# A change to a kernel

A Trainium2 kernel in Tile for eight cores. Each change is traced through the code before it is run; then its result is given, and at the end why.

## The inputs

From the reference program:

~~~python
kernel_name = 'mk_macaron_d2_jaxref_r8_098385'
~~~

The reference program's inputs, by name, type and shape, before any split over the cores:

~~~text
L0_attn_Z_in: bfloat16 [4, 256, 256]
L0_attn_A_l: bfloat16 [32, 32]
L0_attn_r_l: bfloat16 [1]
L0_attn_B_l: bfloat16 [32, 32]
L0_attn_C_l: bfloat16 [32, 32]
L0_ffn_rn_pre1: bfloat16 [256]
L0_ffn_rn_pre2: bfloat16 [256]
L0_ffn_rn_post1: bfloat16 [256]
L0_ffn_rn_post2: bfloat16 [256]
L0_ffn_rn_post: bfloat16 [256]
L0_ffn_w_gate: bfloat16 [256, 1024]
L0_ffn_w_up: bfloat16 [256, 1024]
L0_ffn_w_down: bfloat16 [1024, 256]
L0_ffn_router_w: bfloat16 [256, 8]
L0_ffn_router_scale: bfloat16 [256]
L0_ffn_per_expert_scale: bfloat16 [8]
L0_ffn_we_gate: bfloat16 [8, 256, 128]
L0_ffn_we_up: bfloat16 [8, 256, 128]
L0_ffn_we_down: bfloat16 [8, 128, 256]
L1_attn_w_dkv: bfloat16 [128, 256]
L1_attn_w_q: bfloat16 [256, 256]
L1_attn_w_uk: bfloat16 [256, 128]
L1_attn_w_uv: bfloat16 [256, 128]
L1_attn_w_o: bfloat16 [256, 256]
L1_ffn_wg: bfloat16 [256, 8]
L1_ffn_w1: bfloat16 [8, 128, 256]
L1_ffn_w2: bfloat16 [8, 256, 128]
~~~

## The kernel

This version passes the check below.

~~~python
import numpy as np
from concourse import mybir
import concourse.bass as bass
from concourse.libnrt import (
    PhysicalAddress,
    get_dma_mask_from_physical,
    logical_to_physical_core_id,
)
BF = mybir.dt.bfloat16
FH = mybir.dt.float16
F32 = mybir.dt.float32
ALU = mybir.AluOpType
ACT = mybir.ActivationFunctionType
AX = mybir.AxisListType
POOL = mybir.EngineType.Pool
ENG = {mybir.EngineType.PE, mybir.EngineType.Activation, mybir.EngineType.DVE, mybir.EngineType.Pool}
NEG = -30000.0
RT = (1.0 + 1e-6) ** -0.5
def input_shard_spec():
    return {"L0_attn_Z_in": (("core_a", "core_b"), "hbm", None)}
def _route(arm, target):
    phys = logical_to_physical_core_id(target, arm.node_id_4)
    pa = PhysicalAddress.from_phys(phys, node_id=arm.node_id_4)
    mask = get_dma_mask_from_physical(arm.pa.phys, pa.phys)
    return dict(pid=pa.pnc, routing_id=pa.rid, dma_engine_mask=mask), bin(mask).count("1")
def _count(arm, source, target):
    a, b = (logical_to_physical_core_id(k, arm.node_id_4) for k in (source, target))
    return bin(get_dma_mask_from_physical(a, b)).count("1")
def kernel(tc, ins, outs):
    nc = tc.nc
    V, S, G, PE = nc.vector, nc.scalar, nc.gpsimd, nc.tensor
    out = outs[0]
    groups = [list(range(8))]
    pcol = np.zeros((8, 128, 4), np.float32)
    for k in range(8):
        half = k % 2
        pcol[k, :, 0] = 1.0
        if half == 0:
            pcol[k, :32, 0] = 0.0
        pcol[k, :, 1] = 1.0 - half
        pcol[k, :, 2] = half
    pcol_d = nc.inline_tensor(pcol, name="pcol_d")
    eps_row = np.zeros((2, 385), np.float16)
    eps_row[:, 0:128] = 1.0
    eps_row[0, 384] = 0.016
    eps_row[1, 384] = 0.016 - np.float64(eps_row[0, 384])
    eps_d = nc.inline_tensor(eps_row, name="eps_d")
    ident_d = nc.inline_tensor(np.eye(128, dtype=np.float16), name="ident_d")
    qi, ki = np.meshgrid(np.arange(128), np.arange(128), indexing="ij")
    own = np.where(ki <= qi, (ki - qi) / 16.0, NEG)
    own_d = nc.inline_tensor(np.stack([own, own.T], 1).astype(np.float16), name="own_d")
    rem = [np.full((128, 128), NEG), (ki - qi - 128) / 16.0]
    rem_d = nc.inline_tensor(np.stack([np.stack([rem[k % 2], rem[k % 2].T], 1) for k in range(8)]).astype(np.float16),
                             name="rem_d")
    with (
        tc.sbuf_pool(name="w", bufs=1) as W,
        tc.sbuf_pool(name="a", bufs=2) as A,
        tc.sbuf_pool(name="st", bufs=2) as ST,
        tc.psum_pool(name="ps", bufs=8) as PS,
        tc.manual_schedule(engines=ENG),
    ):
        def ps(shape, dtype=F32):
            return PS.tile(shape, dtype, tag="ps", name="ps")
        xb = W.tile([128, 256], BF, name="xb")
        wg = W.tile([128, 2, 1024], BF, name="wg")
        wu = W.tile([128, 2, 1024], BF, name="wu")
        eg = W.tile([128, 8, 2, 128], BF, name="eg")
        eu = W.tile([128, 8, 2, 128], BF, name="eu")
        wd = W.tile([128, 8, 256], BF, name="wd")
        ed = W.tile([128, 8, 256], BF, name="ed")
        ident = W.tile([128, 128], FH, name="ident")
        rn = W.tile([128, 3, 2], BF, name="rn")
        rwb = W.tile([128, 2, 8], BF, name="rwb")
        pesb = W.tile([128, 8], BF, name="pesb")
        post = W.tile([128, 3, 256], BF, name="post")
        pc = W.tile([128, 4], F32, name="pc")
        abc = W.tile([32, 3, 32], BF, name="abc")
        rl = W.tile([128, 1], BF, name="rl")
        w1n = W.tile([128, 8, 256], BF, name="w1n")
        w2n = W.tile([128, 8, 2, 128], BF, name="w2n")
        wgr = W.tile([128, 2, 8], BF, name="wgr")
        wqn = W.tile([128, 2, 256], BF, name="wqn")
        won = W.tile([128, 2, 256], BF, name="won")
        wdkvn = W.tile([128, 256], BF, name="wdkvn")
        wukn = W.tile([128, 2, 128], BF, name="wukn")
        wuvn = W.tile([128, 2, 128], BF, name="wuvn")
        bias = W.tile([128, 2, 2, 128], FH, name="bias")
        epsr = W.tile([2, 385], FH, name="epsr")
        def vec(k):
            return ins["L0_ffn_" + k].rearrange("(p j) -> p j", j=2)
        dma = nc.sync.dma_start
        dma(out=xb[:], in_=ins["L0_attn_Z_in"].rearrange("a s d -> (a s) d"))
        dma(out=wg[:], in_=ins["L0_ffn_w_gate"].rearrange("(p j) n -> p j n", j=2))
        dma(out=ident[:], in_=ident_d[:])
        dma(out=rn[:, 0, :], in_=vec("rn_pre1"))
        dma(out=wu[:], in_=ins["L0_ffn_w_up"].rearrange("(p j) n -> p j n", j=2))
        dma(out=rn[:, 1, :], in_=vec("rn_pre2"))
        dma(out=rn[:, 2, :], in_=vec("router_scale"))
        dma(out=rwb[:], in_=ins["L0_ffn_router_w"].rearrange("(p j) e -> p j e", j=2))
        dma(out=epsr[:], in_=eps_d[:])
        dma(out=pesb[:], in_=ins["L0_ffn_per_expert_scale"][:].partition_broadcast(128))
        dma(out=eg[:], in_=ins["L0_ffn_we_gate"].rearrange("e (p j) m -> p e j m", j=2))
        dma(out=eu[:], in_=ins["L0_ffn_we_up"].rearrange("e (p j) m -> p e j m", j=2))
        dma(out=wd[:], in_=ins["L0_ffn_w_down"].rearrange("(c p) n -> p c n", p=128))
        for b in range(2):
            dma(out=ed[:, 4 * b:4 * b + 4], in_=ins["L0_ffn_we_down"][4 * b:4 * b + 4].rearrange("e m h -> m e h"))
        for i, k in enumerate(("rn_post1", "rn_post2", "rn_post")):
            dma(out=post[:, i, :], in_=ins["L0_ffn_" + k][:].partition_broadcast(128))
        for i, k in enumerate(("A_l", "B_l", "C_l")):
            dma(out=abc[:, i, :], in_=ins["L0_attn_" + k][:, :])
        dma(out=rl[:], in_=ins["L0_attn_r_l"][:].partition_broadcast(128))
        pid = nc.sync.partition_id()
        dma(out=pc[:], in_=pcol_d[bass.ds(pid, 1), :, :].rearrange("o p c -> (o p) c"))
        dma(out=w1n[:], in_=ins["L1_ffn_w1"].rearrange("e h d -> h e d"))
        dma(out=w2n[:], in_=ins["L1_ffn_w2"].rearrange("e (p j) h -> p e j h", j=2))
        dma(out=wqn[:], in_=ins["L1_attn_w_q"].rearrange("(c p) d -> p c d", p=128))
        dma(out=won[:], in_=ins["L1_attn_w_o"].rearrange("(c p) d -> p c d", p=128))
        dma(out=wdkvn[:], in_=ins["L1_attn_w_dkv"][:, :])
        dma(out=wukn[:], in_=ins["L1_attn_w_uk"].rearrange("(c p) k -> p c k", p=128))
        dma(out=wuvn[:], in_=ins["L1_attn_w_uv"].rearrange("(c p) k -> p c k", p=128))
        dma(out=wgr[:], in_=ins["L1_ffn_wg"].rearrange("(c p) e -> p c e", p=128))
        dma(out=bias[:, 0], in_=own_d[:])
        dma(out=bias[:, 1], in_=rem_d[bass.ds(pid, 1), :, :, :].rearrange("o p v t -> (o p) v t"))
        fz = W.tile([128, 512], BF, name="fz")
        V.memset(fz[:], 0.0)
        cpow = W.tile([128, 2], F32, name="cpow")
        G.memset(cpow[:], -0.5)
        o = W.tile([128, 257], F32, name="o")
        G.memset(o[:, 256:257], 0.016)
        er = W.tile([1, 640], BF, name="er")
        G.memset(er[:], 0.0)
        G.memset(er[:, 127:128], 1.0)
        G.memset(er[:, 639:640], -1e30)
        gt = W.tile([64, 64], FH, name="gt")
        G.memset(gt[:], 0.0)
        negm = W.tile([128, 2, 4, 64], FH, name="negm")
        vas = [W.tile([128, 16, 17], FH, name=f"va{s}") for s in range(2)]
        zs = W.tile([64, 256], FH, name="zs")
        ckr = W.tile([128, 128], FH, name="ckr")
        every = W.tile([128, 8, 256], BF, name="every")
        dummy = W.tile([128, 2], F32, name="dummy")
        S.activation(out=dummy[:, 0:1], in_=fz[:, 0:1], func=ACT.Gelu_apprx_tanh)
        def fill(n, cols=512):
            if n:
                p = ps([128, 512])
                for _ in range(n):
                    PE.matmul(p[:, 0:cols], lhsT=fz[:, 0:128], rhs=fz[:, 0:cols], start=True, stop=True)
        fill(8)
        rnf = W.tile([128, 3, 2], F32, name="rnf")
        rwf = W.tile([128, 2, 8], F32, name="rwf")
        rwh = W.tile([128, 2, 2, 8], FH, name="rwh")
        pesh = W.tile([128, 8], F32, name="pesh")
        posth = W.tile([128, 256], F32, name="posth")
        def rsq(i, eps, name, e=G):
            o = ST.tile([128, 1], F32, name=name)
            u = ST.tile([128, 1], F32, name="u")
            e.tensor_scalar(out=u[:], in0=i, scalar1=eps, scalar2=None, op0=ALU.add)
            G.tensor_tensor(out=o[:], in0=u[:], in1=cpow[:, 0:1], op=ALU.pow)
            return o
        def copy(e, out, in_):
            if e is S:
                S.copy(out=out, in_=in_)
            else:
                V.tensor_copy(out=out, in_=in_)
        def stats(x):
            s6 = ST.tile([128, 6], F32, name="s6")
            V.bn_stats(out=s6[:], in_=x)
            mv = ST.tile([128, 2], F32, name="mv")
            V.bn_aggr(out=mv[:], in_=s6[:])
            return mv
        def normed(x, eps):
            mv = stats(x)
            rs = rsq(mv[:, 1:2], eps, "rs", V)
            z = A.tile([128, 256], FH, name="z")
            V.tensor_scalar(out=z[:], in0=x, scalar1=mv[:, 0:1], scalar2=rs[:], op0=ALU.subtract, op1=ALU.mult)
            return z
        def ffn0(x, first, hook1=lambda: None, hook2=lambda: None):
            mv = stats(x)
            rs = rsq(mv[:, 1:2], 1e-11 / (1.0 + 1e-6), "rs", V)
            y = A.tile([128, 256], FH, name="y")
            V.tensor_scalar(out=y[:], in0=x, scalar1=mv[:, 0:1], scalar2=rs[:], op0=ALU.subtract, op1=ALU.mult)
            if first:
                V.tensor_scalar(out=rnf[:, 0], in0=rn[:, 0], scalar1=RT, scalar2=None, op0=ALU.mult)
            yp = ps([128, 2, 128], FH)
            yv = y[:].rearrange("t (p j) -> t j p", j=2)
            for j in range(2):
                PE.transpose(yp[:, j, :], yv[:, j, :], ident[:])
            y1 = A.tile([128, 2, 128], FH, name="y1")
            y2 = A.tile([128, 2, 128], FH, name="y2")
            yr = A.tile([128, 2, 128], FH, name="yr")
            V.tensor_scalar(out=y1[:, 0, :], in0=yp[:, 0, :], scalar1=rnf[:, 0, 0:1], scalar2=None, op0=ALU.mult)
            V.tensor_scalar(out=y1[:, 1, :], in0=yp[:, 1, :], scalar1=rnf[:, 0, 1:2], scalar2=None, op0=ALU.mult)
            S.copy(out=yr[:], in_=yp[:])
            if first:
                V.tensor_scalar(out=rnf[:, 1:3], in0=rn[:, 1:3], scalar1=RT, scalar2=None, op0=ALU.mult)
            for j in range(2):
                V.tensor_scalar(out=y2[:, j, :], in0=yp[:, j, :], scalar1=rnf[:, 1, j:j + 1], scalar2=None, op0=ALU.mult)
            if first:
                for j in range(2):
                    V.tensor_scalar(out=rwf[:, j, :], in0=rwb[:, j, :], scalar1=rnf[:, 2, j:j + 1], scalar2=0.0625,
                                    op0=ALU.mult, op1=ALU.mult)
                V.tensor_copy(out=rwh[:, 0], in_=rwf[:])
                V.tensor_tensor(out=rwh[:, 1], in0=rwf[:], in1=rwh[:, 0], op=ALU.subtract)
                V.tensor_scalar(out=pesh[:], in0=pesb[:], scalar1=0.5, scalar2=None, op0=ALU.mult)
            def half(b, w, y):
                p = ps([128, 4, 128])
                for i in range(4):
                    for j in range(2):
                        PE.matmul(p[:, i, :], lhsT=w(4 * b + i, j), rhs=y[:, j, :], start=(j == 0), stop=(j == 1))
                return p
            def gelu(p):
                g = A.tile([128, 4, 128], FH, name="g")
                S.activation(out=g[:], in_=p[:], func=ACT.Gelu_apprx_tanh)
                return g
            h = A.tile([128, 8, 128], FH, name="h")
            hm = A.tile([128, 8, 128], FH, name="hm")
            affb = A.tile([128, 8, 128], FH, name="affb")
            dg, du = (lambda n, j: wg[:, j, n * 128:(n + 1) * 128]), (lambda n, j: wu[:, j, n * 128:(n + 1) * 128])
            mg, mu = (lambda n, j: eg[:, n, j, :]), (lambda n, j: eu[:, n, j, :])
            lg = ps([128, 8])
            def router():
                for i, (j, hl) in enumerate(((0, 0), (0, 1), (1, 0), (1, 1))):
                    PE.matmul(lg[:], lhsT=yr[:, j, :], rhs=rwh[:, hl, j, :], start=(i == 0), stop=(i == 3))
            pg0, pu0 = half(0, dg, y1), half(0, du, y1)
            if not first:
                router()
            pg1, pu1 = half(1, dg, y1), half(1, du, y1)
            if first:
                router()
            g0 = gelu(pg0)
            top = ST.tile([128, 8], F32, name="top")
            V.max(out=top[:], in_=lg[:])
            hb = ST.tile([128, 1], F32, name="hb")
            V.tensor_scalar(out=hb[:], in0=top[:, 0:1], scalar1=top[:, 1:2], scalar2=-0.5, op0=ALU.add, op1=ALU.mult)
            V.tensor_tensor(out=h[:, 0:4, :], in0=pu0[:], in1=g0[:], op=ALU.mult)
            th = ST.tile([128, 8], F32, name="th")
            S.activation(out=th[:], in_=lg[:], func=ACT.Tanh, bias=hb[:], scale=1.0)
            mk = ST.tile([128, 8], F32, name="mk")
            V.scalar_tensor_tensor(out=mk[:], in0=lg[:], scalar=top[:, 1:2], in1=pesh[:], op0=ALU.is_ge, op1=ALU.mult)
            aff = ST.tile([128, 8], FH, name="aff")
            V.scalar_tensor_tensor(out=aff[:], in0=th[:], scalar=1.0, in1=mk[:], op0=ALU.add, op1=ALU.mult)
            g1 = gelu(pg1)
            V.tensor_tensor(out=h[:, 4:8, :], in0=pu1[:], in1=g1[:], op=ALU.mult)
            xc = A.tile([128, 256], F32, name="xc0")
            G.tensor_scalar(out=xc[:], in0=x, scalar1=mv[:, 0:1], scalar2=None, op0=ALU.subtract)
            ve = ST.tile([128, 1], F32, name="ve")
            G.tensor_scalar(out=ve[:], in0=mv[:, 1:2], scalar1=1e-5, scalar2=None, op0=ALU.add)
            if first:
                G.memset(wqt[:], 0.0)
                G.memset(wukt[:], 0.0)
                for s in range(2):
                    G.memset(vas[s][:, :, 16:17], 1.0)
                G.memset(negm[:], 0.0)
            def spread(b, e):
                pa = ps([128, 4, 128])
                for i in range(4):
                    PE.matmul(pa[:, i, :], lhsT=aff[:, 4 * b + i:4 * b + i + 1].to_broadcast([128, 128]), rhs=ident[:],
                              start=True, stop=True)
                copy(e, affb[:, 4 * b:4 * b + 4, :], pa[:])
            pgs = [half(0, mg, y2)]
            gs = [gelu(pgs[0])]
            if first:
                pgs.append(half(1, mg, y2))
            spread(0, V)
            spread(1, S)
            if not first:
                pgs.append(half(1, mg, y2))
            gs.append(gelu(pgs[1]))
            for b in range(2):
                ga = A.tile([128, 4, 128], FH, name="ga")
                V.tensor_tensor(out=ga[:], in0=gs[b][:], in1=affb[:, 4 * b:4 * b + 4, :], op=ALU.mult)
                pu = half(b, mu, y2)
                V.tensor_tensor(out=hm[:, 4 * b:4 * b + 4, :], in0=pu[:], in1=ga[:], op=ALU.mult)
            junk = A.tile([128, 257], F32, name="junk")
            junkv = A.tile([128, 256], F32, name="junkv")
            def square(p, n):
                s = ST.tile([128, 1], F32, name="ss" + n)
                S.activation(out=junk[:, 0:p.shape[1]], in_=p, func=ACT.Square, scale=0.0625,
                             accum_out=s[:])
                return s
            pd = ps([128, 256])
            for i in range(8):
                PE.matmul(pd[:], lhsT=h[:, i, :], rhs=wd[:, i, :], start=(i == 0), stop=(i == 7))
            sd = square(pd[:], "d")
            if first:
                S.activation(out=posth[:], in_=post[:, 2, :], func=ACT.Copy, scale=0.5)
            rd = rsq(sd[:], 1e-6, "rrd")
            t1 = A.tile([128, 256], F32, name="t1")
            V.scalar_tensor_tensor(out=t1[:], in0=pd[:], scalar=rd[:], in1=post[:, 0, :], op0=ALU.mult, op1=ALU.mult)
            pm = ps([128, 257])
            PE.matmul(pm[:], lhsT=epsr[:, 0:128], rhs=epsr[:, 128:385], start=True, stop=False)
            for i in range(8):
                PE.matmul(pm[:, 0:256], lhsT=hm[:, i, :], rhs=ed[:, i, :], start=False, stop=(i == 7))
            sm = square(pm[:], "m")
            rm = ST.tile([128, 1], F32, name="rm")
            G.tensor_tensor(out=rm[:], in0=sm[:], in1=cpow[:, 0:1], op=ALU.pow)
            t2 = A.tile([128, 256], F32, name="t2")
            hook1()
            V.tensor_tensor(out=t2[:], in0=pm[:, 0:256], in1=post[:, 1, :], op=ALU.mult)
            V.scalar_tensor_tensor(out=o[:, 0:256], in0=t2[:], scalar=rm[:], in1=t1[:], op0=ALU.mult, op1=ALU.add)
            so = square(o[:], "o")
            ro = ST.tile([128, 1], F32, name="ro")
            G.tensor_tensor(out=ro[:], in0=so[:], in1=cpow[:, 0:1], op=ALU.pow)
            op = A.tile([128, 256], F32, name="op")
            sop = ST.tile([128, 1], F32, name="sop")
            V.scalar_tensor_tensor(out=op[:], in0=o[:, 0:256], scalar=1.0, in1=posth[:], op0=ALU.mult, op1=ALU.mult,
                                   accum_out=sop[:])
            sq = square(op[:], "q")
            nmo = ST.tile([128, 1], F32, name="nmo")
            V.tensor_scalar(out=nmo[:], in0=sop[:], scalar1=-1.0 / 256, scalar2=None, op0=ALU.mult)
            xo = A.tile([128, 256], F32, name="xo")
            def whole():
                V.scalar_tensor_tensor(out=xo[:], in0=op[:], scalar=ro[:], in1=x, op0=ALU.mult, op1=ALU.add)
            cov = ST.tile([128, 1], F32, name="cov")
            nvo = ST.tile([128, 1], F32, name="nvo")
            def spreads():
                V.scalar_tensor_tensor(out=junkv[:], in0=xc[:], scalar=2.0 / 256, in1=op[:], op0=ALU.mult, op1=ALU.mult,
                                       accum_out=cov[:])
                V.scalar_tensor_tensor(out=nvo[:], in0=nmo[:], scalar=nmo[:], in1=sq[:], op0=ALU.mult, op1=ALU.subtract)
            def rscale():
                w = ST.tile([128, 1], F32, name="w")
                V.scalar_tensor_tensor(out=w[:], in0=nvo[:], scalar=ro[:], in1=cov[:], op0=ALU.mult, op1=ALU.subtract)
                v = ST.tile([128, 1], F32, name="v")
                V.scalar_tensor_tensor(out=v[:], in0=w[:], scalar=ro[:], in1=ve[:], op0=ALU.mult, op1=ALU.subtract,
                                       reverse1=True)
                vp = ST.tile([128, 1], F32, name="vp")
                V.tensor_scalar(out=vp[:], in0=v[:], scalar1=1e-5, scalar2=None, op0=ALU.max)
                rs = ST.tile([128, 1], F32, name="rs")
                G.tensor_tensor(out=rs[:], in0=vp[:], in1=cpow[:, 0:1], op=ALU.pow)
                return rs
            if first:
                spreads()
                rs = rscale()
                whole()
                mo = ST.tile([128, 1], F32, name="mo")
                V.scalar_tensor_tensor(out=mo[:], in0=nmo[:], scalar=ro[:], in1=mv[:, 0:1], op0=ALU.mult, op1=ALU.subtract,
                                       reverse1=True)
                z = A.tile([128, 256], FH, name="z")
                V.tensor_scalar(out=z[:], in0=xo[:], scalar1=mo[:], scalar2=rs[:], op0=ALU.subtract, op1=ALU.mult)
                return xo, z
            opc = A.tile([128, 256], F32, name="opc")
            V.tensor_scalar(out=opc[:], in0=op[:], scalar1=nmo[:], scalar2=None, op0=ALU.add)
            xoc = A.tile([128, 256], FH, name="xoc")
            V.scalar_tensor_tensor(out=xoc[:], in0=opc[:], scalar=ro[:], in1=xc[:], op0=ALU.mult, op1=ALU.add)
            def late_scale():
                spreads()
                return rscale()
            return xo, xoc, whole, late_scale
        identb = W.tile([128, 128], BF, name="identb")
        w1t = W.tile([128, 2, 8, 128], BF, name="w1t")
        w2t = W.tile([128, 8, 2, 128], BF, name="w2t")
        wqt = W.tile([128, 2, 4, 128], BF, name="wqt")
        wot = W.tile([128, 2, 256], BF, name="wot")
        wdkvt = W.tile([128, 2, 128], BF, name="wdkvt")
        wukt = W.tile([128, 4, 128], BF, name="wukt")
        wuvt = W.tile([128, 256], BF, name="wuvt")
        def tw1(c):
            p = ps([128, 8, 128], BF)
            for e in range(8):
                PE.transpose(p[:, e, :], w1n[:, e, c * 128:(c + 1) * 128], identb[:])
            return lambda e: copy(e, w1t[:, c], p[:])
        def tw2(b):
            p = ps([128, 4, 2, 128], BF)
            for e in range(4):
                for j in range(2):
                    PE.transpose(p[:, e, j, :], w2n[:, 4 * b + e, j, :], identb[:])
            return lambda e: copy(e, w2t[:, 4 * b:4 * b + 4], p[:])
        def twq():
            p = ps([128, 2, 2, 128], BF)
            for c in range(2):
                for oc in range(2):
                    PE.transpose(p[:, c, oc, :], wqn[:, oc, c * 128:(c + 1) * 128], identb[:])
            def evac():
                for c in range(2):
                    S.activation(out=wqt[:, c].rearrange("d g (i r) -> d (g i) r", r=32)[:, :, 0:16],
                                 in_=p[:, c].rearrange("d o (h r) -> d (o h) r", r=16), func=ACT.Copy, scale=0.25)
            return evac
        def two():
            p = ps([128, 2, 2, 128], BF)
            for c in range(2):
                for oc in range(2):
                    PE.transpose(p[:, c, oc, :], won[:, oc, c * 128:(c + 1) * 128], identb[:])
            return lambda e: copy(e, wot[:], p[:].rearrange("d c o q -> d c (o q)"))
        def tkv():
            p = ps([128, 6, 128], BF)
            for c in range(2):
                PE.transpose(p[:, c, :], wdkvn[:, c * 128:(c + 1) * 128], identb[:])
                PE.transpose(p[:, 2 + c, :], wukn[:, c, :], identb[:])
                PE.transpose(p[:, 4 + c, :], wuvn[:, c, :], identb[:])
            def evac(e):
                copy(e, wdkvt[:], p[:, 0:2, :])
                copy(e, wukt[:].rearrange("d g (i r) -> d (g i) r", r=32)[:, :, 0:16],
                     p[:, 2:4, :].rearrange("d o (h r) -> d (o h) r", r=16))
                copy(e, wuvt[:], p[:, 4:6, :].rearrange("d o q -> d (o q)"))
            return evac
        ccx = tc.collective(replica_groups=groups, shared_outs=[zs[32:64, :]], sems=1, stream="x")
        cx = ccx.__enter__()
        c2 = W.tile([32, 2, 32], BF, name="c2")
        mt = W.tile([128, 128], FH, name="mt")
        rd_ = W.tile([128, 1], F32, name="rdm")
        kb = W.tile([128, 1], F32, name="kb")
        late = []
        def consts():
            for i in range(2):
                V.tensor_copy(out=c2[:, i, :], in_=abc[:, 2, :])
            V.tensor_copy(out=identb[:], in_=ident[:])
            gtp = ps([64, 32])
            PE.matmul(gtp[:], lhsT=c2[:].rearrange("k a b -> k (a b)"), rhs=abc[:, 1, :], start=True, stop=True)
            atp = ps([32, 32], BF)
            PE.transpose(atp[:], abc[:, 0, :], identb[0:32, 0:32])
            fill(8)
            late.extend((gtp, atp, tw1(0), tw1(1), tw2(0), tw2(1)))
        x1, z = ffn0(xb[:], True, consts)
        gtp, atp, e10, e11, e20, e21 = late
        V.tensor_copy(out=zs[0:32, :], in_=z[0:32, :])
        xz = A.tile([128, 256], F32, name="xz")
        n = 0
        for arm in tc.SwitchCoreId([POOL], n=128):
            to, n = _route(arm, arm.logical ^ 1)
            cx.remote_dma(zs[32:64, :], z[0:32, :], remote_sem=cx.sems[0], **to)
        V.tensor_reduce(out=kb[:], in_=ident[:, 16:128:32], axis=AX.X, op=ALU.add)
        cx.wait_inc(cx.sems[0], n, acquire=[zs[32:64, :]])
        ccx.__exit__(None, None, None)
        cck = tc.collective(replica_groups=groups, shared_outs=[ckr[:]], sems=1, stream="kv")
        ck_ = cck.__enter__()
        V.tensor_scalar(out=gt[0:32, 0:32], in0=gtp[0:32, :], scalar1=pc[0:32, 1:2], scalar2=None, op0=ALU.mult)
        V.tensor_scalar(out=gt[32:64, 32:64], in0=gtp[32:64, :], scalar1=pc[32:64, 2:3], scalar2=None, op0=ALU.mult)
        V.tensor_tensor(out=rd_[:], in0=rl[:], in1=pc[:, 0:1], op=ALU.mult)
        V.tensor_scalar(out=mt[:], in0=ident[:], scalar1=rd_[:], scalar2=None, op0=ALU.mult)
        V.scalar_tensor_tensor(out=mt[0:32, 0:32], in0=atp[:], scalar=pc[0:32, 1:2], in1=mt[0:32, 0:32],
                               op0=ALU.mult, op1=ALU.add)
        G.tensor_tensor(out=xz[:], in0=x1[:], in1=z[:], op=ALU.add)
        zmp = ps([128, 2, 128])
        for c in range(2):
            PE.matmul(zmp[:, c, :], lhsT=z[:, c * 128:(c + 1) * 128], rhs=mt[:], start=True, stop=True)
        zm = A.tile([128, 2, 128], FH, name="zm")
        e10(S)
        S.copy(out=zm[:], in_=zmp[:])
        e11(V)
        sp = [ps([128, 256]) for _ in range(2)]
        PE.matmul(sp[1][:], lhsT=er[:, 0:128], rhs=er[:, 384:640], start=True, stop=False)
        gxp = ps([64, 256])
        PE.matmul(gxp[:], lhsT=gt[:], rhs=zs[:], start=True, stop=True)
        gx = A.tile([64, 256], FH, name="gx")
        V.tensor_copy(out=gx[:], in_=gxp[:])
        PE.matmul(sp[0][:], lhsT=zs[:, 0:128], rhs=gx[:], start=True, stop=True)
        PE.matmul(sp[1][:], lhsT=zs[:, 128:256], rhs=gx[:], start=False, stop=True)
        att = A.tile([128, 2, 256], FH, name="att")
        S.activation(out=att[:, 0, :], in_=sp[0][:], func=ACT.Relu)
        V.tensor_scalar(out=att[:, 1, :], in0=sp[1][:], scalar1=0.0, scalar2=None, op0=ALU.max)
        e20(S)
        yp = ps([128, 256])
        for c in range(2):
            PE.matmul(yp[:], lhsT=zm[:, c, :], rhs=att[:, c, :], start=(c == 0), stop=(c == 1))
        x2 = A.tile([128, 256], F32, name="x2")
        V.tensor_tensor(out=x2[:], in0=yp[:], in1=xz[:], op=ALU.add)
        e21(S)
        eq = twq()
        eq()
        eo = two()
        ek = tkv()
        ek(S)
        fill(3)
        x3, xoc, whole, rscale = ffn0(x2[:], False, lambda: eo(V))
        S.activation(out=dummy[:, 1:2], in_=fz[:, 0:1], func=ACT.Exp)
        fill(11)
        def ffn1(x, xc, xo, rscale, extra):
            banks = [ps([128, 4, 128]), ps([128, 2, 128]), ps([128, 2, 128])]
            for p in banks:
                c = p.shape[1] * 128
                PE.matmul(p[:].rearrange("h e t -> h (e t)"), lhsT=fz[:, 0:128], rhs=fz[:, 0:c], start=True, stop=False)
            xp = ps([128, 2, 128], FH)
            for c in range(2):
                PE.transpose(xp[:, c, :], xc[:, c * 128:(c + 1) * 128], ident[:])
            xt = A.tile([128, 2, 128], FH, name="xt")
            V.tensor_copy(out=xt[:], in_=xp[:])
            lg = ps([128, 8])
            for c in range(2):
                PE.matmul(lg[:], lhsT=xt[:, c, :], rhs=wgr[:, c, :], start=(c == 0), stop=(c == 1))
            top = ST.tile([128, 8], F32, name="top")
            V.max(out=top[:], in_=lg[:])
            mb = ST.tile([128, 8], BF, name="mb")
            V.tensor_scalar(out=mb[:], in0=lg[:], scalar1=top[:, 3:4], scalar2=-1e30, op0=ALU.is_lt, op1=ALU.mult)
            rs = rscale()
            rh = ST.tile([128, 1], F32, name="rh")
            G.tensor_scalar(out=rh[:], in0=rs[:], scalar1=0.5, scalar2=None, op0=ALU.mult)
            h = A.tile([128, 8, 128], FH, name="h")
            where = [(banks[0], e) for e in range(4)] + [(banks[1], 0), (banks[1], 1), (banks[2], 0), (banks[2], 1)]
            for b in range(2):
                for e in range(4 * b, 4 * b + 4):
                    p, i = where[e]
                    for c in range(2):
                        PE.matmul(p[:, i, :], lhsT=w1t[:, c, e, :], rhs=xt[:, c, :], start=False, stop=False)
                for e in range(4 * b, 4 * b + 4):
                    p, i = where[e]
                    PE.matmul(p[:, i, :], lhsT=mb[:, e:e + 1].to_broadcast([128, 128]), rhs=identb[:],
                              start=False, stop=(i == p.shape[1] - 1))
            S.activation(out=h[:, 0:4, :], in_=banks[0][:], func=ACT.Relu)
            V.tensor_scalar(out=h[:, 4:6, :], in0=banks[1][:], scalar1=0.0, scalar2=None, op0=ALU.max)
            S.activation(out=h[:, 6:8, :], in_=banks[2][:], func=ACT.Relu)
            extra()
            po = ps([128, 2, 128])
            for e in range(8):
                PE.matmul(po[:].rearrange("t j p -> t (j p)"), lhsT=h[:, e, :], rhs=w2t[:, e].rearrange("h j p -> h (j p)"),
                          start=(e == 0), stop=(e == 7))
            V.scalar_tensor_tensor(out=xo.rearrange("t (p j) -> t j p", j=2), in0=po[:], scalar=rh[:],
                                   in1=x.rearrange("t (p j) -> t j p", j=2), op0=ALU.mult, op1=ALU.add)
        x4 = A.tile([128, 256], F32, name="x4")
        ffn1(x3[:], xoc, x4[:], rscale, whole)
        def masked(s, v):
            p = ps([128, 4, 128])
            PE.matmul(p[:], lhsT=ident[:], rhs=bias[:, s, v, :].unsqueeze(1).to_broadcast([128, 4, 128]),
                      start=True, stop=False)
            return p
        p0 = [masked(0, 0) for _ in range(3)]
        fill(3)
        z = normed(x4[:], 1e-5)
        xp = ps([128, 2, 128], FH)
        for c in range(2):
            PE.transpose(xp[:, c, :], z[:, c * 128:(c + 1) * 128], ident[:])
        zt = A.tile([128, 2, 128], FH, name="xt")
        V.tensor_copy(out=zt[:], in_=xp[:])
        ckp = ps([128, 128])
        for c in range(2):
            PE.matmul(ckp[:], lhsT=wdkvt[:, c, :], rhs=zt[:, c, :], start=(c == 0), stop=(c == 1))
        qp = [ps([128, 2, 128]) for _ in range(2)]
        for g in range(4):
            for c in range(2):
                PE.matmul(qp[g // 2][:, g % 2, :], lhsT=wqt[:, c, g, :], rhs=zt[:, c, :], start=(c == 0), stop=(c == 1))
        ck = W.tile([128, 128], FH, name="ck")
        V.tensor_copy(out=ck[:], in_=ckp[:])
        qt = W.tile([128, 4, 128], FH, name="qt")
        kts = [W.tile([128, 4, 128], FH, name=f"kt{s}") for s in range(2)]
        kp = [ps([128, 2, 128]) for _ in range(2)]
        for g in range(4):
            PE.matmul(kp[g // 2][:, g % 2, :], lhsT=wukt[:, g, :], rhs=ck[:], start=True, stop=True)
        p0.append(masked(0, 0))
        S.copy(out=qt[:, 0:2, :], in_=qp[0][:])
        V.tensor_copy(out=qt[:, 2:4, :], in_=qp[1][:])
        V.tensor_scalar(out=kts[0][:, 0:2, :], in0=kp[0][:], scalar1=kb[:], scalar2=None, op0=ALU.add)
        S.activation(out=kts[0][:, 2:4, :], in_=kp[1][:], func=ACT.Identity, bias=kb[:])
        for arm in tc.SwitchCoreId([POOL], n=128):
            to, n = _route(arm, arm.logical ^ 1)
            ck_.remote_dma(ckr[:], ck[:], remote_sem=ck_.sems[0], **to)
        ck_.wait_inc(ck_.sems[0], n, acquire=[ckr[:]])
        cck.__exit__(None, None, None)
        cco = tc.collective(replica_groups=groups, shared_outs=[every[:, 1:8, :]], sems=1, stream="out")
        co = cco.__enter__()
        nmx = [W.tile([128, 16], F32, name=f"nmx{s}") for s in range(2)]
        def scores(p, s, tiles, kq):
            for g in range(4):
                for i in tiles:
                    r = slice(32 * i, 32 * i + 32)
                    a, b = (kts[s], kq) if kq is not qt else (kq, kts[s])
                    PE.matmul(p[i][:, g, :], lhsT=a[r, g, :], rhs=b[r, g, :], start=False, stop=(g == 3))
        def rowmax(p, s, i):
            V.tensor_reduce(out=nmx[s][:, 4 * i:4 * i + 4], in_=p[i][:], axis=AX.X, op=ALU.max, negate=True)
        scores(p0, 0, range(4), qt)
        for i in range(4):
            rowmax(p0, 0, i)
        vp = ps([128, 16, 16])
        PE.matmul(vp[:].rearrange("t h r -> t (h r)"), lhsT=ck[:], rhs=wuvt[:], start=True, stop=True)
        S.copy(out=vas[0][:, :, 0:16], in_=vp[:])
        p1 = {0: masked(1, 0)}
        kp = ps([128, 4, 128])
        for g in range(4):
            PE.matmul(kp[:, g, :], lhsT=wukt[:, g, :], rhs=ckr[:], start=True, stop=True)
        S.activation(out=kts[1][:], in_=kp[:], func=ACT.Identity, bias=kb[:])
        vp = ps([128, 16, 16])
        PE.matmul(vp[:].rearrange("t h r -> t (h r)"), lhsT=ckr[:], rhs=wuvt[:], start=True, stop=True)
        p1 = [p1[0], masked(1, 0)]
        scores(p1, 1, (0, 1), qt)
        qs = []
        for k in range(2):
            r = slice(64 * k, 64 * k + 64)
            p = ps([128, 4, 128])
            PE.matmul(p[r], lhsT=fz[:, 0:64], rhs=fz[:].rearrange("p (g t) -> p g t", g=4), start=True, stop=False)
            for g in range(4):
                for c in range(2):
                    PE.matmul(p[r, g, :], lhsT=wqt[:, c, g, r], rhs=zt[:, c, :], start=False, stop=False)
            qs.append(p)
            if k == 0:
                p1 += [masked(1, 0) for _ in range(2)]
                scores(p1, 1, (2, 3), qt)
        S.copy(out=vas[1][:, :, 0:16], in_=vp[:])
        qt2 = W.tile([128, 4, 128], FH, name="qt2")
        pts = [W.tile([128, 16, 128], FH, name=f"pt{s}") for s in range(2)]
        pb = {}
        for k in range(2):
            two_ = (2 * k, 2 * k + 1)
            for i in two_:
                rowmax(p1, 1, i)
            for s, i in ((0, two_[0]), (0, two_[1]), (1, two_[0]), (1, two_[1])):
                pb[s, i] = masked(s, 1)
            V.tensor_tensor(out=negm[:, k].rearrange("q g (i r) -> q i g r", r=32)[:, :, :, 16],
                            in0=nmx[1][:, 8 * k:8 * k + 8].rearrange("q (i g) -> q i g", i=2),
                            in1=nmx[0][:, 8 * k:8 * k + 8].rearrange("q (i g) -> q i g", i=2), op=ALU.min)
            r = slice(64 * k, 64 * k + 64)
            for g in range(4):
                PE.matmul(qs[k][r, g, :], lhsT=negm[:, k, g, :], rhs=ident[:], start=False, stop=(g == 3))
            copy((S, V)[k], qt2[r], qs[k][r])
            for s in range(2):
                scores({i: pb[s, i] for i in two_}, s, two_, qt2)
            for s, i in ((0, two_[0]), (0, two_[1]), (1, two_[0]), (1, two_[1])):
                S.activation(out=pts[s][:, 4 * i:4 * i + 4, :], in_=pb[s, i][:], func=ACT.Exp)
        ov = ps([128, 4, 4, 17])
        rc = ST.tile([128, 4, 4], F32, name="rc")
        ao = A.tile([128, 256], FH, name="ao")
        aov = ao[:].rearrange("q (g i r) -> q g i r", i=4, r=16)
        for i in range(4):
            if i < 3:
                fill(2)
            for g in range(4):
                for s in range(2):
                    PE.matmul(ov[:, g, i, :], lhsT=pts[s][:, 4 * i + g, :], rhs=vas[s][:, 4 * g + i, :],
                              start=(s == 0), stop=(s == 1))
            V.reciprocal(out=rc[:, :, i], in_=ov[:, :, i, 16])
            V.tensor_tensor(out=aov[:, :, i, :], in0=ov[:, :, i, 0:16],
                            in1=rc[:, :, i].unsqueeze(2).to_broadcast([128, 4, 16]), op=ALU.mult)
        aop = ps([128, 2, 128], FH)
        for c in range(2):
            PE.transpose(aop[:, c, :], ao[:, c * 128:(c + 1) * 128], ident[:])
        aot = A.tile([128, 2, 128], FH, name="aot")
        V.tensor_copy(out=aot[:], in_=aop[:])
        op_ = ps([128, 256])
        for c in range(2):
            PE.matmul(op_[:], lhsT=aot[:, c, :], rhs=wot[:, c, :], start=(c == 0), stop=(c == 1))
        x5 = A.tile([128, 256], F32, name="x5")
        V.tensor_tensor(out=x5[:], in0=op_[:], in1=x4[:], op=ALU.add)
        mv = stats(x5[:])
        xc = A.tile([128, 256], FH, name="xc")
        V.tensor_scalar(out=xc[:], in0=x5[:], scalar1=mv[:, 0:1], scalar2=None, op0=ALU.subtract)
        fill(4)
        fin = every[:, 0, :]
        ffn1(x5[:], xc, fin, lambda: rsq(mv[:, 1:2], 1e-5, "rs"), lambda: None)
        for arm in tc.SwitchCoreId([POOL, mybir.EngineType.SP], n=128):
            r = arm.logical % 8
            base = arm.logical - r
            if r:
                to, _ = _route(arm, base)
                co.remote_dma(every[:, r, :], fin, remote_sem=co.sems[0], **to)
            else:
                co.wait_entry_barrier(synchronizes=[every[:, 1:8, :]])
                n = sum(_count(arm, base + q, base) for q in range(1, 8))
                co.wait_inc(co.sems[0], n, acquire=[every[:, 1:8, :]])
                nc.sync.dma_start(out=out.rearrange("a (h p) d -> p (a h) d", p=128), in_=every[:])
        cco.__exit__(None, None, None)
~~~

## The check

Each version is built for the chip and then run in the instruction-level simulator with its race detector on. The run must end, and the outputs must be finite and agree with the reference within bounds. A version can fail by a data race, a semaphore race, a deadlock, NaN or inf, wrong values, a read of memory that it has not written, or a refusal by the build. The simulator fills memory that was never written with NaN and refuses most reads of bytes that still belong to an earlier tile. Tile gives a tile its slot at its first write; tiles of one tag take their slots in the order in which the code first writes them, while other ready work may be reordered; a deadlock over slots is found when the kernel is built.

## Change 1, to the kernel above

~~~diff
--- before.py
+++ after.py
@@ -47,20 +47,26 @@
     eps_d = nc.inline_tensor(eps_row, name="eps_d")
     ident_d = nc.inline_tensor(np.eye(128, dtype=np.float16), name="ident_d")
     qi, ki = np.meshgrid(np.arange(128), np.arange(128), indexing="ij")
-    own = np.where(ki <= qi, (ki - qi) / 16.0, NEG)
+    own = np.where(ki <= qi, ki / 16.0, NEG)
     own_d = nc.inline_tensor(np.stack([own, own.T], 1).astype(np.float16), name="own_d")
-    rem = [np.full((128, 128), NEG), (ki - qi - 128) / 16.0]
-    rem_d = nc.inline_tensor(np.stack([np.stack([rem[k % 2], rem[k % 2].T], 1) for k in range(8)]).astype(np.float16),
-                             name="rem_d")
+    crow = np.zeros((8, 640), np.float16)
+    crow[:, 17:128:32] = 1.0
+    crow[0::2, 128:] = NEG
+    crow[1::2, 128:] = np.tile((np.arange(128) - 128) / 16.0, 4)
+    crow_d = nc.inline_tensor(crow, name="crow_d")
     with (
         tc.sbuf_pool(name="w", bufs=1) as W,
         tc.sbuf_pool(name="a", bufs=2) as A,
         tc.sbuf_pool(name="st", bufs=2) as ST,
-        tc.psum_pool(name="ps", bufs=8) as PS,
+        tc.psum_pool(name="ps", bufs=1) as PS,
         tc.manual_schedule(engines=ENG),
     ):
-        def ps(shape, dtype=F32):
-            return PS.tile(shape, dtype, tag="ps", name="ps")
+        turn = [0]
+        def ps(shape, dtype=F32, bank=None):
+            if bank is None:
+                bank = turn[0] % 8
+                turn[0] += 1
+            return PS.tile(shape, dtype, tag=f"ps{bank}", name="ps")
         xb = W.tile([128, 256], BF, name="xb")
         wg = W.tile([128, 2, 1024], BF, name="wg")
         wu = W.tile([128, 2, 1024], BF, name="wu")
@@ -84,7 +90,8 @@
         wdkvn = W.tile([128, 256], BF, name="wdkvn")
         wukn = W.tile([128, 2, 128], BF, name="wukn")
         wuvn = W.tile([128, 2, 128], BF, name="wuvn")
-        bias = W.tile([128, 2, 2, 128], FH, name="bias")
+        bias = W.tile([128, 2, 128], FH, name="bias")
+        crow_t = W.tile([1, 640], FH, name="crow_t")
         epsr = W.tile([2, 385], FH, name="epsr")
         def vec(k):
             return ins["L0_ffn_" + k].rearrange("(p j) -> p j", j=2)
@@ -106,21 +113,21 @@
             dma(out=ed[:, 4 * b:4 * b + 4], in_=ins["L0_ffn_we_down"][4 * b:4 * b + 4].rearrange("e m h -> m e h"))
         for i, k in enumerate(("rn_post1", "rn_post2", "rn_post")):
             dma(out=post[:, i, :], in_=ins["L0_ffn_" + k][:].partition_broadcast(128))
+        dma(out=w1n[:], in_=ins["L1_ffn_w1"].rearrange("e h d -> h e d"))
         for i, k in enumerate(("A_l", "B_l", "C_l")):
             dma(out=abc[:, i, :], in_=ins["L0_attn_" + k][:, :])
         dma(out=rl[:], in_=ins["L0_attn_r_l"][:].partition_broadcast(128))
+        dma(out=w2n[:], in_=ins["L1_ffn_w2"].rearrange("e (p j) h -> p e j h", j=2))
         pid = nc.sync.partition_id()
         dma(out=pc[:], in_=pcol_d[bass.ds(pid, 1), :, :].rearrange("o p c -> (o p) c"))
-        dma(out=w1n[:], in_=ins["L1_ffn_w1"].rearrange("e h d -> h e d"))
-        dma(out=w2n[:], in_=ins["L1_ffn_w2"].rearrange("e (p j) h -> p e j h", j=2))
         dma(out=wqn[:], in_=ins["L1_attn_w_q"].rearrange("(c p) d -> p c d", p=128))
         dma(out=won[:], in_=ins["L1_attn_w_o"].rearrange("(c p) d -> p c d", p=128))
         dma(out=wdkvn[:], in_=ins["L1_attn_w_dkv"][:, :])
         dma(out=wukn[:], in_=ins["L1_attn_w_uk"].rearrange("(c p) k -> p c k", p=128))
         dma(out=wuvn[:], in_=ins["L1_attn_w_uv"].rearrange("(c p) k -> p c k", p=128))
         dma(out=wgr[:], in_=ins["L1_ffn_wg"].rearrange("(c p) e -> p c e", p=128))
-        dma(out=bias[:, 0], in_=own_d[:])
-        dma(out=bias[:, 1], in_=rem_d[bass.ds(pid, 1), :, :, :].rearrange("o p v t -> (o p) v t"))
+        dma(out=bias[:], in_=own_d[:])
+        dma(out=crow_t[:], in_=crow_d[bass.ds(pid, 1), :])
         fz = W.tile([128, 512], BF, name="fz")
         V.memset(fz[:], 0.0)
         cpow = W.tile([128, 2], F32, name="cpow")
@@ -134,15 +141,16 @@
         gt = W.tile([64, 64], FH, name="gt")
         G.memset(gt[:], 0.0)
         negm = W.tile([128, 2, 4, 64], FH, name="negm")
+        kb = W.tile([128, 2], F32, name="kb")
         vas = [W.tile([128, 16, 17], FH, name=f"va{s}") for s in range(2)]
         zs = W.tile([64, 256], FH, name="zs")
         ckr = W.tile([128, 128], FH, name="ckr")
         every = W.tile([128, 8, 256], BF, name="every")
         dummy = W.tile([128, 2], F32, name="dummy")
         S.activation(out=dummy[:, 0:1], in_=fz[:, 0:1], func=ACT.Gelu_apprx_tanh)
-        def fill(n, cols=512):
+        def fill(n, cols=512, bank=None):
             if n:
-                p = ps([128, 512])
+                p = ps([128, 512], bank=bank)
                 for _ in range(n):
                     PE.matmul(p[:, 0:cols], lhsT=fz[:, 0:128], rhs=fz[:, 0:cols], start=True, stop=True)
         fill(8)
@@ -398,7 +406,6 @@
         c2 = W.tile([32, 2, 32], BF, name="c2")
         mt = W.tile([128, 128], FH, name="mt")
         rd_ = W.tile([128, 1], F32, name="rdm")
-        kb = W.tile([128, 1], F32, name="kb")
         late = []
         def consts():
             for i in range(2):
@@ -418,7 +425,8 @@
         for arm in tc.SwitchCoreId([POOL], n=128):
             to, n = _route(arm, arm.logical ^ 1)
             cx.remote_dma(zs[32:64, :], z[0:32, :], remote_sem=cx.sems[0], **to)
-        V.tensor_reduce(out=kb[:], in_=ident[:, 16:128:32], axis=AX.X, op=ALU.add)
+        for i in range(2):
+            V.tensor_reduce(out=kb[:, i:i + 1], in_=ident[:, 16 + i:128:32], axis=AX.X, op=ALU.add)
         cx.wait_inc(cx.sems[0], n, acquire=[zs[32:64, :]])
         ccx.__exit__(None, None, None)
         cck = tc.collective(replica_groups=groups, shared_outs=[ckr[:]], sems=1, stream="kv")
@@ -507,23 +515,23 @@
                                    in1=x.rearrange("t (p j) -> t j p", j=2), op0=ALU.mult, op1=ALU.add)
         x4 = A.tile([128, 256], F32, name="x4")
         ffn1(x3[:], xoc, x4[:], rscale, whole)
-        def masked(s, v):
-            p = ps([128, 4, 128])
-            PE.matmul(p[:], lhsT=ident[:], rhs=bias[:, s, v, :].unsqueeze(1).to_broadcast([128, 4, 128]),
+        def masked(v, bank):
+            p = ps([128, 4, 128], bank=bank)
+            PE.matmul(p[:], lhsT=ident[:], rhs=bias[:, v, :].unsqueeze(1).to_broadcast([128, 4, 128]),
                       start=True, stop=False)
             return p
-        p0 = [masked(0, 0) for _ in range(3)]
-        fill(3)
+        p0 = [masked(0, i) for i in range(4)]
+        fill(2, bank=4)
         z = normed(x4[:], 1e-5)
-        xp = ps([128, 2, 128], FH)
+        xp = ps([128, 2, 128], FH, bank=7)
         for c in range(2):
             PE.transpose(xp[:, c, :], z[:, c * 128:(c + 1) * 128], ident[:])
         zt = A.tile([128, 2, 128], FH, name="xt")
         V.tensor_copy(out=zt[:], in_=xp[:])
-        ckp = ps([128, 128])
+        ckp = ps([128, 128], bank=7)
         for c in range(2):
             PE.matmul(ckp[:], lhsT=wdkvt[:, c, :], rhs=zt[:, c, :], start=(c == 0), stop=(c == 1))
-        qp = [ps([128, 2, 128]) for _ in range(2)]
+        qp = [ps([128, 2, 128], bank=4 + k) for k in range(2)]
         for g in range(4):
             for c in range(2):
                 PE.matmul(qp[g // 2][:, g % 2, :], lhsT=wqt[:, c, g, :], rhs=zt[:, c, :], start=(c == 0), stop=(c == 1))
@@ -531,14 +539,13 @@
         V.tensor_copy(out=ck[:], in_=ckp[:])
         qt = W.tile([128, 4, 128], FH, name="qt")
         kts = [W.tile([128, 4, 128], FH, name=f"kt{s}") for s in range(2)]
-        kp = [ps([128, 2, 128]) for _ in range(2)]
+        kp = [ps([128, 2, 128], bank=6 + k) for k in range(2)]
         for g in range(4):
             PE.matmul(kp[g // 2][:, g % 2, :], lhsT=wukt[:, g, :], rhs=ck[:], start=True, stop=True)
-        p0.append(masked(0, 0))
-        S.copy(out=qt[:, 0:2, :], in_=qp[0][:])
-        V.tensor_copy(out=qt[:, 2:4, :], in_=qp[1][:])
-        V.tensor_scalar(out=kts[0][:, 0:2, :], in0=kp[0][:], scalar1=kb[:], scalar2=None, op0=ALU.add)
-        S.activation(out=kts[0][:, 2:4, :], in_=kp[1][:], func=ACT.Identity, bias=kb[:])
+        S.activation(out=qt[:, 0:2, :], in_=qp[0][:], func=ACT.Identity, bias=kb[:, 1:2])
+        V.tensor_scalar(out=qt[:, 2:4, :], in0=qp[1][:], scalar1=kb[:, 1:2], scalar2=None, op0=ALU.add)
+        V.tensor_scalar(out=kts[0][:, 0:2, :], in0=kp[0][:], scalar1=kb[:, 0:1], scalar2=None, op0=ALU.add)
+        S.activation(out=kts[0][:, 2:4, :], in_=kp[1][:], func=ACT.Identity, bias=kb[:, 0:1])
         for arm in tc.SwitchCoreId([POOL], n=128):
             to, n = _route(arm, arm.logical ^ 1)
             ck_.remote_dma(ckr[:], ck[:], remote_sem=ck_.sems[0], **to)
@@ -552,58 +559,62 @@
                 for i in tiles:
                     r = slice(32 * i, 32 * i + 32)
                     a, b = (kts[s], kq) if kq is not qt else (kq, kts[s])
-                    PE.matmul(p[i][:, g, :], lhsT=a[r, g, :], rhs=b[r, g, :], start=False, stop=(g == 3))
+                    PE.matmul(p[i][:, g, :], lhsT=a[r, g, :], rhs=b[r, g, :], start=(s == 1), stop=(s == 1 or g == 3))
         def rowmax(p, s, i):
             V.tensor_reduce(out=nmx[s][:, 4 * i:4 * i + 4], in_=p[i][:], axis=AX.X, op=ALU.max, negate=True)
+        def values(s, src, bank):
+            vp = ps([128, 16, 16], bank=bank)
+            PE.matmul(vp[:].rearrange("t h r -> t (h r)"), lhsT=src[:], rhs=wuvt[:], start=True, stop=True)
+            return lambda: S.copy(out=vas[s][:, :, 0:16], in_=vp[:])
         scores(p0, 0, range(4), qt)
         for i in range(4):
             rowmax(p0, 0, i)
-        vp = ps([128, 16, 16])
-        PE.matmul(vp[:].rearrange("t h r -> t (h r)"), lhsT=ck[:], rhs=wuvt[:], start=True, stop=True)
-        S.copy(out=vas[0][:, :, 0:16], in_=vp[:])
-        p1 = {0: masked(1, 0)}
-        kp = ps([128, 4, 128])
+        values(0, ck, 4)()
+        kp = ps([128, 4, 128], bank=6)
+        PE.matmul(kp[:].rearrange("r g t -> r (g t)"), lhsT=crow_t[:, 0:128], rhs=crow_t[:, 128:640], start=True, stop=False)
+        fill(1, bank=7)
         for g in range(4):
-            PE.matmul(kp[:, g, :], lhsT=wukt[:, g, :], rhs=ckr[:], start=True, stop=True)
-        S.activation(out=kts[1][:], in_=kp[:], func=ACT.Identity, bias=kb[:])
-        vp = ps([128, 16, 16])
-        PE.matmul(vp[:].rearrange("t h r -> t (h r)"), lhsT=ckr[:], rhs=wuvt[:], start=True, stop=True)
-        p1 = [p1[0], masked(1, 0)]
+            PE.matmul(kp[:, g, :], lhsT=wukt[:, g, :], rhs=ckr[:], start=False, stop=(g == 3))
+        S.activation(out=kts[1][:], in_=kp[:], func=ACT.Identity, bias=kb[:, 0:1])
+        ev = values(1, ckr, 5)
+        ev()
+        qa = ps([128, 4, 128], bank=7)
+        PE.matmul(qa[0:64], lhsT=fz[:, 0:64], rhs=fz[:].rearrange("p (g t) -> p g t", g=4), start=True, stop=False)
+        for g in range(4):
+            for c in range(2):
+                PE.matmul(qa[0:64, g, :], lhsT=wqt[:, c, g, 0:64], rhs=zt[:, c, :], start=False, stop=False)
+        p1 = [ps([128, 4, 128], bank=b) for b in (4, 0, 1, 2)]
         scores(p1, 1, (0, 1), qt)
-        qs = []
-        for k in range(2):
-            r = slice(64 * k, 64 * k + 64)
-            p = ps([128, 4, 128])
-            PE.matmul(p[r], lhsT=fz[:, 0:64], rhs=fz[:].rearrange("p (g t) -> p g t", g=4), start=True, stop=False)
-            for g in range(4):
-                for c in range(2):
-                    PE.matmul(p[r, g, :], lhsT=wqt[:, c, g, r], rhs=zt[:, c, :], start=False, stop=False)
-            qs.append(p)
-            if k == 0:
-                p1 += [masked(1, 0) for _ in range(2)]
-                scores(p1, 1, (2, 3), qt)
-        S.copy(out=vas[1][:, :, 0:16], in_=vp[:])
+        scores(p1, 1, (2, 3), qt)
         qt2 = W.tile([128, 4, 128], FH, name="qt2")
         pts = [W.tile([128, 16, 128], FH, name=f"pt{s}") for s in range(2)]
-        pb = {}
-        for k in range(2):
-            two_ = (2 * k, 2 * k + 1)
-            for i in two_:
+        def least(k):
+            for i in (2 * k, 2 * k + 1):
                 rowmax(p1, 1, i)
-            for s, i in ((0, two_[0]), (0, two_[1]), (1, two_[0]), (1, two_[1])):
-                pb[s, i] = masked(s, 1)
             V.tensor_tensor(out=negm[:, k].rearrange("q g (i r) -> q i g r", r=32)[:, :, :, 16],
                             in0=nmx[1][:, 8 * k:8 * k + 8].rearrange("q (i g) -> q i g", i=2),
                             in1=nmx[0][:, 8 * k:8 * k + 8].rearrange("q (i g) -> q i g", i=2), op=ALU.min)
-            r = slice(64 * k, 64 * k + 64)
-            for g in range(4):
-                PE.matmul(qs[k][r, g, :], lhsT=negm[:, k, g, :], rhs=ident[:], start=False, stop=(g == 3))
-            copy((S, V)[k], qt2[r], qs[k][r])
+        def weigh(k, banks):
+            two_ = (2 * k, 2 * k + 1)
             for s in range(2):
-                scores({i: pb[s, i] for i in two_}, s, two_, qt2)
-            for s, i in ((0, two_[0]), (0, two_[1]), (1, two_[0]), (1, two_[1])):
-                S.activation(out=pts[s][:, 4 * i:4 * i + 4, :], in_=pb[s, i][:], func=ACT.Exp)
-        ov = ps([128, 4, 4, 17])
+                scores(banks[s], s, two_, qt2)
+            for s in range(2):
+                for i in two_:
+                    S.activation(out=pts[s][:, 4 * i:4 * i + 4, :], in_=banks[s][i][:], func=ACT.Exp)
+        least(0)
+        ba = [{0: masked(1, 3), 1: masked(1, 5)}, {i: ps([128, 4, 128], bank=b) for i, b in ((0, 6), (1, 4))}]
+        for g in range(4):
+            PE.matmul(qa[0:64, g, :], lhsT=negm[:, 0, g, :], rhs=ident[:], start=False, stop=(g == 3))
+        S.activation(out=qt2[0:64], in_=qa[0:64], func=ACT.Identity, bias=kb[0:64, 1:2])
+        least(1)
+        weigh(0, ba)
+        qb = ps([128, 4, 128], bank=0)
+        for g in range(4):
+            PE.matmul(qb[64:128, g, :], lhsT=negm[:, 1, g, :], rhs=ident[:], start=True, stop=True)
+        V.tensor_tensor(out=qt2[64:128], in0=qb[64:128], in1=qt[64:128], op=ALU.add)
+        bb = [{2: masked(1, 1), 3: masked(1, 2)}, {i: ps([128, 4, 128], bank=b) for i, b in ((2, 7), (3, 3))}]
+        weigh(1, bb)
+        ov = ps([128, 4, 4, 17], bank=5)
         rc = ST.tile([128, 4, 4], F32, name="rc")
         ao = A.tile([128, 256], FH, name="ao")
         aov = ao[:].rearrange("q (g i r) -> q g i r", i=4, r=16)
~~~

### Trace

1. Inventory, in diff order.
 - `own` loses its `- qi` term. `rem_d` is replaced by `crow_d`, (8, 640) fp16.
 - The PSUM pool goes from one tag with `bufs=8` to `bufs=1` with tags `ps0`..`ps7`. The tag comes from `turn[0] % 8` or an explicit `bank`.
 - `bias` shrinks to [128, 2, 128], and `crow_t` [1, 640] is new.
 - The loads of `w1n` and `w2n` move earlier. The loads of `bias` and `crow_t` change.
 - `kb` becomes [128, 2], `fill` gains `bank`, and two reduces write `kb`.
 - `masked(v, bank)`, `p0`, `xp`, `ckp`, `qp` and `kp` take explicit banks. The `qt` evacuations add `kb[:, 1:2]`.
 - `scores` flags change. `values`, `least`, `weigh`, `qa`, `qb`, `ba` and `bb` replace the old loops, and `ov` goes to bank 5.

2. Bias arithmetic. Subtracting qi/16 from a whole row changes no softmax. Adding it back gives ki/16 for own keys and (ki-128)/16 for remote keys, which is what `own` and `crow[1::2, 128:]` hold. All are exact in fp16, and -30000 is a multiple of 16, so it is exact as well. Even cores get NEG for every remote key, so `min` with `nmx[0]` picks the own maximum. The values agree.

3. Row 17. `crow[:, 17:128:32] = 1.0` puts the bias in rows 17, 49, 81 and 113 of `kp`. `ident[:, 17:128:32]` reduces to ones on the same partitions, so `qt` has 1 there. `wqt` and `wukt` are zero there by `G.memset(wqt[:], 0.0)` and `G.memset(wukt[:], 0.0)`. `kts[0]` has 0 in row 17, so own scores get nothing from it. The layout `(g t)` matches `np.tile(..., 4)`. Correct.

4. New operands. The DMA of `crow_d[bass.ds(pid, 1), :]` is [1, 640] to [1, 640]. The matmul has K=1, M=128, N=512 in one bank. `kb` is written before its readers in `qt` and `kts`. `V.tensor_tensor(out=qt2[64:128], in0=qb[64:128], in1=qt[64:128]...)` has only one PSUM input, and all its operands start at partition 64. Legal.

5. Flags in `scores`. For s=1 each of the four g matmuls has start=True in one bank. By the Trainium skill's PSUM page, `first_mm` clears bits over the bank and leaves data alone. Nothing later accumulates on g=0..2, so those values remain. For s=0 start is False after `masked`. Within one `scores` call each i has its own bank, so its row tiles do not share one. Fine.

6. The pool change. Before, a new tile could take any of eight free slots. Now default tile number n must take tag n mod 8, whose single slot is free only when tile n-8 has had its last access. Question: does any tile live past the first write of the tile eight later? `tc.manual_schedule(engines=ENG)` names PE, Activation, DVE and Pool, so those queues follow the code.

7. First trips.
 - `fill(8)` is 0. In the first `ffn0`: `yp` 1, `lg` 2, `pg0` 3, `pu0` 4, `pg1` 5, `pu1` 6, `pgs[0]` 7, `pgs[1]` 8 (tag 0).
 - The spreads are 9 and 10 (tags 1, 2). `yp` and `lg` are already read.
 - `pu` is 11 and 12 (tags 3, 4), after `pg0` and `pu0` are read. `pd` is 13 (tag 5) and `pm` 14 (tag 6), after `pg1` and `pu1`.
 - `consts`: `gtp` 15 (tag 7), `atp` 16 (0), `fill` 17 (1), `tw1` 18 and 19 (2, 3), `tw2` 20 and 21 (4, 5). Tile 21 needs `pd`, whose last reader is `t1`, written before `hook1()`. All free.

8. Middle trips.
 - `zmp` 22 (6) follows the `t2` read of `pm`. `sp` is 23 and 24 (7, 0), after `gt` and `mt` read `gtp` and `atp`. `gxp` is 25 (1).
 - `yp` 26 (2) follows `e10(S)`. `twq` is 27 (3), after `e11(V)`.
 - `two` is 28 (4), after `e20(S)`. `tkv` is 29 (5), after `e21(S)`. `fill(3)` is 30 (6).

9. Second `ffn0`. `yp` is 31 (7), `lg` 32 (0), `pg0` 33 (1), `pu0` 34 (2), `pg1` 35 (3) and `pu1` 36 (tag 4). Tile 35 replaces `twq`, which `eq()` has already drained. Tile 36 replaces the tile of `two`. Who drains that one? `eo = two()` only returns the copy. It is run by `lambda: eo(V)`, passed as `hook1`, and `hook1()` stands after `sm = square(pm[:], "m")`.

10. The cycle, followed through.
 - PE cannot write `pu1` (from `half(1, du, y1)`) until tag `ps4` is released.
 - The release needs `eo(V)`, a DVE copy into `wot`.
 - In the DVE queue that copy stands behind `V.tensor_tensor(out=h[:, 4:8, :], in0=pu1[:], in1=g1[:], op=ALU.mult)`, which needs `pu1`.
 - The hook also follows the `t1` read of `pd`, whose matmuls stand behind `pu1` on PE.

 Each waits for the other.

11. Does the count depend on anything uncertain? From `two`: `tkv` +1, `fill(3)` +2, `yp` +3, `lg` +4, `pg0` +5, `pu0` +6, `pg1` +7, `pu1` +8. None passes `bank`, so each advances `turn`. The distance of 8 does not depend on any earlier count. With the old shared tag, `pu1` could take any other drained slot. The hunks leave `two`, `ffn0` and the hook untouched.

12. Remaining default tiles. `pgs[0]` 37 (5) follows `ek(S)`. The last tile of `ffn1`, `po`, is 51 (3), and its predecessor `pd` 43 is read. These add no fault.

13. Attention banks. `qa` (7) is drained before `bb` takes 7. `ba` takes 4 after `least(0)` reads `p1[0]`. `qb` takes 0 after `p1[1]` is read. `bb` takes 1 and 2 after `least(1)`, and 3 after the Exp on `ba[0][0]`. `ov` takes 5 after its Exp. Program order closes each.

14. Weighing. The new arithmetic, operands and attention banks hold. The round-robin tags give `pu1` of the second `ffn0` the slot of the undrained `two` tile, and the draining copy is queued behind `pu1`'s own reader. This holds on every schedule that keeps the manual order, and the build should meet it before anything runs. The forecast is a slot deadlock. The remaining doubt is only whether the builder would move that copy ahead.

Verdict before the run: it deadlocks (chance of passing: 5 in 100).

### Result

The version deadlocked.

~~~text
concourse.bass_interp.DeadlockException: Deadlock detected!
Tile ps_742 (needed by I-743, InstMatmult from kernel.py::217) is waiting for a slot of tag 'ps4' of pool 'ps' (bufs=1); all of that tag's slots are held by ps_667.
If the tiles on a line above must be live at the same time, raise bufs= for their tag or give some of them another tag.
Core 0, ins I-744, InstMatmult from kernel.py::217 deadlocked waiting for instruction I-743, InstMatmult from kernel.py::217 to start in instruction I-744
Core 0, ins I-745, InstMatmult from kernel.py::217 deadlocked waiting for instruction I-744, InstMatmult from kernel.py::217 to start in instruction I-745
Core 0, ins I-749, InstMatmult from kernel.py::217 deadlocked waiting for instruction I-744, InstMatmult from kernels/tile_own_6
~~~

## Why change 1 failed

Another version passed the same check. Against the failing version:

~~~diff
--- before.py
+++ after.py
@@ -468,8 +468,9 @@
         eo = two()
         ek = tkv()
         ek(S)
+        eo(S)
         fill(3)
-        x3, xoc, whole, rscale = ffn0(x2[:], False, lambda: eo(V))
+        x3, xoc, whole, rscale = ffn0(x2[:], False)
         S.activation(out=dummy[:, 1:2], in_=fz[:, 0:1], func=ACT.Exp)
         fill(11)
         def ffn1(x, xc, xo, rscale, extra):
@@ -620,7 +621,7 @@
         aov = ao[:].rearrange("q (g i r) -> q g i r", i=4, r=16)
         for i in range(4):
             if i < 3:
-                fill(2)
+                fill(2, bank=0)
             for g in range(4):
                 for s in range(2):
                     PE.matmul(ov[:, g, i, :], lhsT=pts[s][:, 4 * i + g, :], rhs=vas[s][:, 4 * g + i, :],
~~~

The change replaces one tag with `bufs=8` by eight tags with `bufs=1`, and `ps` hands them out by `turn[0] % 8`. Rule, from the message and the code: a tile waits for its own tag's only slot, even if other banks are free.

Counting default tiles from 0, `two()` makes tile 28, tag `ps4`. Then come `tkv` 29, `fill(3)` 30, `yp` 31, `lg` 32, `pg0` 33, `pu0` 34, `pg1` 35 and `pu1` 36, again `ps4`. Tile 28 is drained only by `eo(V)`, passed as `lambda: eo(V)` and run at `hook1()`. In the DVE order that copy stands behind the `h[:, 4:8, :]` product, which reads `pu1`, and behind the `t1` read of `pd`, which PE fills after `pu1`. So `pu1` waits for itself. The message names tag `ps4` and two tile ids; pairing them with `pu1` and the tile of `two()` is by count.

In the passing kernel the late `eo(V)` was harmless: `pu1` could take any other drained slot of the eight.

The repair's `eo(S)` before `fill(3)`, with the hook dropped, drains tile 28 before the second `ffn0`. That is a cure. Its other line, `fill(2, bank=0)`, removes a separate cycle of the same kind.

On a chip. The build stops while the instructions are being ordered, so no program exists and nothing reaches a chip.

The trace in hindsight. Steps 9 to 11 decided it: distance 8, tag `ps4`, and a drain queued behind the reader of `pu1`. The result settles the doubt about the builder moving the copy ahead: it did not.

Step 12 is false in "These add no fault". The default tiles do not end at 51: the three `fill(2)` calls in the `ov` loop take 52, 53 and 54, tags 4, 5 and 6. Tile 53, at i=1, needs `ps5`, held by `ov` from `bank=5`, whose later matmuls and reads stand behind that fill. This is a second deadlock (not run alone). The passing version lacks it through `fill(2, bank=0)`.

Step 14 is false in "attention banks hold", for the same reason.

To carry over. When a shared PSUM tag with several slots becomes one single-slot tag per bank, number every default tile to the end of the kernel. For each tile, check that the previous holder of its tag is fully read earlier in queue order, including deferred copies, fills inside loops and tiles placed by explicit bank.
